# A change to a kernel

A Trainium2 kernel in Tile for eight cores. Each change is traced through the code before it is run; then its result is given, and at the end why.

## The inputs

From the reference program:

~~~python
kernel_name = 'mk_recurrent_d2_jaxref_r8_9585d6'
~~~

The reference program's inputs, by name, type and shape, before any split over the cores:

~~~text
L0_attn_x: bfloat16 [4, 512, 128]
L0_attn_Wq: bfloat16 [128, 1024]
L0_attn_Wk: bfloat16 [128, 1024]
L0_attn_Wv: bfloat16 [128, 1024]
L0_attn_Wo: bfloat16 [1024, 128]
L0_attn_betas: bfloat16 [1, 16, 1, 64]
L0_attn_memory0: bfloat16 [1, 16, 64, 64]
L0_attn_z0: bfloat16 [1, 16, 1, 64]
L0_ffn_Wr: bfloat16 [128, 8]
L0_ffn_Wg: bfloat16 [8, 128, 64]
L0_ffn_Wu: bfloat16 [8, 128, 64]
L0_ffn_Wd: bfloat16 [8, 64, 128]
L0_ffn_Sg: bfloat16 [128, 128]
L0_ffn_Su: bfloat16 [128, 128]
L0_ffn_Sd: bfloat16 [128, 128]
L0_ffn_expert_bias: bfloat16 [8]
L1_attn_Wq: bfloat16 [128, 128]
L1_attn_bq: bfloat16 [128]
L1_attn_Wk: bfloat16 [128, 128]
L1_attn_bk: bfloat16 [128]
L1_attn_Wv: bfloat16 [128, 128]
L1_attn_bv: bfloat16 [128]
L1_attn_Wo: bfloat16 [128, 128]
L1_attn_bo: bfloat16 [128]
L1_attn_phase_modulators: bfloat16 [16, 16]
L1_attn_interference_weights: bfloat16 [16]
L1_ffn_wg1: bfloat16 [128, 32]
L1_ffn_bg1: bfloat16 [32]
L1_ffn_wg2: bfloat16 [32, 8]
L1_ffn_w_in: bfloat16 [8, 128, 256]
L1_ffn_w_out: bfloat16 [8, 256, 128]
~~~

## The kernel

This version passes the check below. Parts that the changes do not touch are left out, as marked.

~~~python
import numpy as np
import ml_dtypes
import concourse.bass as bass
from concourse import mybir
BF = mybir.dt.bfloat16
F32 = mybir.dt.float32
I16 = mybir.dt.int16
I32 = mybir.dt.int32
ACTF = mybir.ActivationFunctionType
ALU = mybir.AluOpType
AX = mybir.AxisListType
ALL = ("core_a", "core_b", "hbm")
SCALE1 = float(1.0 / np.sqrt(8.0))
def input_shard_spec():
    return {
        "L0_attn_x": (("core_a", "core_b"), None, None),
        "L0_attn_betas": (None, "hbm", None, None),
        "L0_attn_memory0": (None, "hbm", None, None),
        "L0_attn_z0": (None, "hbm", None, None),
    }
def _consts():
    ident = np.eye(128)
    idx = np.arange(64)
    pos = (idx % 4) * 16 + idx // 4
    mb = np.where(pos[None, :] <= pos[:, None], 0.0, -1e30)
    maskb = np.concatenate([mb, mb], 0)
    e = np.eye(64)
    esel = np.block([[e, e], [e, e]])
    hm = np.kron(np.eye(8), np.ones((8, 16)))
    hmask = np.concatenate([hm, hm], 0)
    vm = np.kron(np.eye(8), np.ones((16, 8)))
    h8 = np.kron(np.eye(8), np.ones((16, 1)))
    selA = np.zeros((128, 128))
    selA[0, :64] = 1
    selA[1, 64:] = 1
    sele = np.zeros((128, 512))
    for k in range(8):
        sele[k, k * 64:(k + 1) * 64] = 1
    ones = np.ones((128, 128))
    negs = np.zeros((128, 128))
    negs[64:72, :] = -np.kron(np.eye(8), np.ones((1, 16)))
    cols = dict(ident=ident, maskb=maskb, esel=esel, hmask=hmask, vm=vm, h8=h8, selA=selA, sele=sele, ones=ones, negs=negs)
    off, parts, o = {}, [], 0
    for k, v in cols.items():
        off[k] = (o, v.shape[1])
        parts.append(v)
        o += v.shape[1]
    return off, np.concatenate(parts, 1)
def kernel(tc, ins, outs):
    nc = tc.nc
    V, S, G, P = nc.vector, nc.scalar, nc.gpsimd, nc.tensor
    out = outs[0]
    off, carr = _consts()
    NCC = carr.shape[1]
    ctab = nc.inline_tensor(carr.astype(ml_dtypes.bfloat16), name="ctab")
    id32t = nc.inline_tensor(np.eye(128, dtype=np.float32), name="id32t")
    pid = nc.partition_id()
    half = pid % 2
    bat = pid // 2
    import contextlib
    with contextlib.ExitStack() as es:
        cp = es.enter_context(tc.tile_pool(name="cp", bufs=1))
        def T(shape, dt=BF, name=None):
            return cp.tile(shape, dt, name=name)
# ... lines 65 to 75 left out
        nc.gpsimd.dma_start(out=id32[:], in_=id32t[:, :])
        def C(k):
            o, n = off[k]
            return ct[:, o:o + n]
# ... lines 80 to 92 left out
        bv4 = ins["L0_attn_betas"][:].rearrange("o (a q p) u v -> (o q) p a (u v)", a=2, q=2)
# ... lines 94 to 114 left out
        w1 = T([128, 4, 128], BF, "w1")
# ... lines 116 to 120 left out
        bvo = T([1, 2, 128], BF, "bvo")
# ... lines 122 to 137 left out
        xn1T = T([128, 256], BF, "xn1T")
        every = T([128, 8, 256], BF, "every")
        x1 = T([128, 2, 128], F32, "x1")
        g1s = T([128, 2, 128], F32, "g1s")
        epsb = T([128, 2], F32, "epsb")
        G.memset(epsb[:], -0.5)
        def layernorm(xin_ap, pool, name):
            st = pool.tile([128, 2, 6], F32, name=name + "st")
            mv = pool.tile([128, 2, 2], F32, name=name + "mv")
# ... lines 147 to 149 left out
            ve = pool.tile([128, 2], F32, name=name + "ve")
            V.tensor_scalar(ve[:], mv[:, :, 1], 1e-5, None, ALU.add)
            rs = pool.tile([128, 2], F32, name=name + "rs")
            G.tensor_tensor(rs[:], ve[:], epsb[:], ALU.pow)
            xn = pool.tile([128, 2, 128], F32, name=name + "xn")
# ... lines 155 to 157 left out
        with tc.tile_pool(name="l0", bufs=1) as lp, tc.tile_pool(name="l0p", bufs=3, space=bass.MemoryType.PSUM) as pp, \
                tc.tile_pool(name="l0q", bufs=2, space=bass.MemoryType.PSUM) as pq:
            def b2(shape=(128, 1024), dt=F32):
                return pp.tile(list(shape), dt, name="b2", tag="b2")
            def b1t(shape=(128, 512), dt=F32):
                return pq.tile(list(shape), dt, name="b1t", tag="b1t")
            xn = layernorm(xt[:], lp, "a")
            xT32 = lp.tile([128, 256], F32, name="xT32")
            xT = lp.tile([128, 256], BF, name="xT")
# ... lines 167 to 171 left out
            def tanh_gate(src, name):
                ps = b1t()
                P.matmul(ps[:, 0:256], C("selA")[0:2, :], src, start=True, stop=True)
                th = lp.tile([128, 256], F32, name=name + "t")
                S.activation(th[:], ps[:, 0:256], ACTF.Tanh, scale=0.5)
                return th
            th1 = tanh_gate(bet[:], "g1")
            gate = lp.tile([128, 4, 64], F32, name="gate")
            V.tensor_scalar(gate[:].rearrange("p a b -> p (a b)"), th1[:], 0.5, 0.5, ALU.mult, ALU.add)
            th2 = tanh_gate(bet2[:].rearrange("q p a v -> q (p a v)"), "g2")
            ig = lp.tile([128, 256], F32, name="ig")
            V.tensor_scalar(ig[:], th2[:], -0.5, 0.5, ALU.mult, ALU.add)
            xTv = xT[:].rearrange("d (q a n) -> d q a n", q=2, a=2)
            Qb = lp.tile([128, 16, 2, 64], BF, name="Qb")
            Kb = lp.tile([128, 16, 2, 64], BF, name="Kb")
            Vb = lp.tile([128, 16, 2, 64], BF, name="Vb")
            eq = lp.tile([128, 16, 2, 64], BF, name="eq")
            ek = lp.tile([128, 16, 2, 64], BF, name="ek")
            for wt, dst, ex in ((wq, Qb, eq), (wk, Kb, ek), (wv, Vb, None)):
                for ch in range(2):
# ... lines 192 to 197 left out
                    for q in range(2):
                        dv = dst[:, :, q].rearrange("p s (c t) -> p c s t", t=4)[:, ch * 8:(ch + 1) * 8]
                        V.tensor_copy(dv, psv[:, q])
                        if ex is not None:
                            S.activation(ex[:, :, q].rearrange("p s (c t) -> p c s t", t=4)[:, ch * 8:(ch + 1) * 8], psv[:, q], ACTF.Exp)
            def fl(t):
                return t[:].rearrange("p s q i -> p (s q i)")
            def flat4(t):
                return t[:].rearrange("p a b i -> p (a b i)")
            sq = lp.tile([128, 16, 2, 64], BF, name="sq")
            sk = lp.tile([128, 16, 2, 64], BF, name="sk")
            for src, ex, dst in ((Kb, ek, sk), (Qb, eq, sq)):
                V.tensor_scalar(fl(ex), fl(ex), 1.0, None, ALU.min)
                r = lp.tile([128, 2048], BF, name="relu", tag="relu", bufs=2)
                V.tensor_scalar(r[:], fl(src), 0.0, None, ALU.max)
                V.tensor_tensor(fl(dst), fl(ex), r[:], ALU.add)
            Pt = lp.tile([128, 2, 16, 64], BF, name="Pt")
            mx = lp.tile([128, 2, 16], F32, name="mx")
# ... lines 216 to 234 left out
            zs = lp.tile([128, 2, 16], F32, name="zs")
            V.tensor_reduce(zs[:], Pt[:], AX.X, ALU.add)
            rz = lp.tile([128, 2, 16], F32, name="rz")
            V.reciprocal(rz[:], zs[:])
            idb = C("ident")
            SK = lp.tile([128, 8, 2, 128], BF, name="SK")
            VV = lp.tile([128, 8, 2, 128], BF, name="VV")
            V2 = lp.tile([128, 8, 2, 128], BF, name="V2")
            PT = lp.tile([128, 2, 8, 128], BF, name="PT")
# ... lines 244 to 261 left out
            acc = lp.tile([128, 8, 4, 64], F32, name="acc")
            zk = lp.tile([128, 16, 2], F32, name="zk")
            V.tensor_reduce(zk[:], sk[:], AX.X, ALU.add)
            zacc = lp.tile([128, 8, 4], F32, name="zacc")
# ... lines 266 to 287 left out
            Mb = lp.tile([128, 8, 4, 64], BF, name="Mb")
            V.tensor_tensor(Mb[:], acc[:], gate[:].unsqueeze(1).to_broadcast([128, 8, 4, 64]), ALU.mult)
            Zb = lp.tile([128, 8, 4], BF, name="Zb")
            V.tensor_copy(Zb[:], zacc[:])
            sqv = sq[:].rearrange("p (s b) q i -> p q s b i", b=2)
            att = lp.tile([128, 2, 8, 2, 64], BF, name="att")
            at2 = lp.tile([128, 2, 8, 2, 64], BF, name="at2")
            for A in range(2):
# ... lines 296 to 304 left out
                rd = lp.tile([128, 16], F32, name="rd", tag="rd", bufs=2)
# ... lines 306 to 323 left out
            attT = lp.tile([128, 2, 16, 16, 4], BF, name="attT")
# ... lines 325 to 339 left out
            s0 = lp.tile([128, 2, 128], F32, name="s0")
            for q in range(2):
                V.tensor_copy(s0[:, q, :], so[q][:, 0:128])
            wr32 = lp.tile([128, 8], F32, name="wr32")
            V.tensor_copy(wr32[:], wr[:])
            eb32 = lp.tile([1, 8], F32, name="eb32")
            V.tensor_copy(eb32[:], eb[:])
            on32 = lp.tile([1, 128], F32, name="on32")
# ... lines 348 to 353 left out
            rwT = lp.tile([8, 2, 128], BF, name="rwT")
# ... lines 355 to 358 left out
            hT = lp.tile([128, 5, 256], BF, name="hT")
            for part in range(5):
# ... lines 361 to 366 left out
                th = lp.tile([128, 256], F32, name="th", tag="th", bufs=2)
                S.activation(th[:], pg[:, 0:256], ACTF.Tanh, scale=0.5)
                u1 = lp.tile([128, 256], F32, name="u1", tag="u1", bufs=2)
# ... lines 370 to 379 left out
            th = lp.tile([128, 256], F32, name="thy")
            S.activation(th[:], yp[:, 0:256], ACTF.Tanh, scale=0.25)
            g4 = lp.tile([128, 256], F32, name="g4")
            V.scalar_tensor_tensor(g4[:], th[:], 1.0, yp[:, 0:256], ALU.add, ALU.mult)
            sg = lp.tile([128, 256], F32, name="sg")
            V.scalar_tensor_tensor(sg[:], g4[:], 0.25, s0[:].rearrange("p a b -> p (a b)"), ALU.mult, ALU.mult)
            V.tensor_tensor(x1[:].rearrange("p a b -> p (a b)"), sg[:], xt[:].rearrange("p a b -> p (a b)"), ALU.add)
            xn2 = layernorm(x1[:], lp, "b")
            pt = b1t()
            for j in range(2):
                P.transpose(pt[:, j * 128:(j + 1) * 128], xn2[:, j, :], id32[:])
            V.tensor_copy(xn1T[:], pt[:, 0:256])
            x2T32 = T([128, 256], F32, "x2T32")
            S.copy(x2T32[:], pt[:, 0:256])
        xall = T([128, 2, 256], BF, "xall")
        with tc.collective(replica_groups=[list(range(8))], shared_outs=[every[:]], sems=1) as cc:
            (recv,) = cc.sems
            inc = cc.remote_dma_broadcast_einops(every[:], xn1T[:], remote_sem=recv, repeat="R p f -> S p R f")
            cc.wait_inc(recv, 16, acquire=[every[:]])
        V.tensor_copy(xall[:].unsqueeze(1), every[:].rearrange("p (b h) f -> p b h f", h=2)[:, bass.ds(bat, 1)])
        with tc.tile_pool(name="l1", bufs=1) as lp, tc.tile_pool(name="l1p", bufs=2, space=bass.MemoryType.PSUM) as pp, \
                tc.tile_pool(name="l1v", bufs=2, space=bass.MemoryType.PSUM) as pv, tc.tile_pool(name="l1c", bufs=1, space=bass.MemoryType.PSUM) as pc:
            def b2(shape=(128, 1024), dt=F32):
                return pp.tile(list(shape), dt, name="t2", tag="t2")
            def b1t(shape=(128, 512), dt=F32):
                return pv.tile(list(shape), dt, name="pvt", tag="pvt")
            wg132 = lp.tile([128, 32], F32, name="wg132")
            V.tensor_copy(wg132[:], wg1[:])
            wg232 = lp.tile([32, 8], F32, name="wg232")
            V.tensor_copy(wg232[:], wg2[:])
            bg32 = lp.tile([32, 1], F32, name="bg32")
            V.tensor_copy(bg32[:], bg1[:])
            pg = b1t()
            P.matmul(pg[0:32, 0:256], wg132[:], x2T32[:], start=True, stop=True)
            ghT = lp.tile([32, 256], F32, name="ghT")
            S.activation(ghT[:], pg[0:32, 0:256], ACTF.Gelu, bias=bg32[:])
            lg = b1t()
            for j in range(2):
                P.matmul(lg[:, j * 8:(j + 1) * 8], ghT[:, j * 128:(j + 1) * 128], wg232[:], start=True, stop=True)
            hT = lp.tile([128, 16, 256], BF, name="hT1")
            for n in range(4):
                ps = b2()
                for m in range(4):
                    e, j = divmod(n * 4 + m, 2)
                    P.matmul(ps[:, m * 256:(m + 1) * 256], win[:, e, j * 128:(j + 1) * 128], xn1T[:], start=True, stop=True)
                S.activation(hT[:, n * 4:(n + 1) * 4, :].rearrange("p a b -> p (a b)"), ps[:], ACTF.Gelu)
            gt = top2(nc, lp, lg[:, 0:16], False)
            yacc = lp.tile([128, 2, 128], F32, name="yacc")
            for j in range(2):
# ... lines 429 to 440 left out
            th = lp.tile([128, 256], F32, name="th1")
# ... lines 442 to 444 left out
            pmr = lp.tile([16, 2, 8, 16], BF, name="pmr")
            V.tensor_copy(pmr[:], pm[:].rearrange("w (g h) -> w g h", g=2).unsqueeze(3).to_broadcast([16, 2, 8, 16]))
            for g in range(2):
                P.matmul(pcm[:, g * 16:(g + 1) * 16], pmr[:, g].rearrange("w h k -> w (h k)"), C("ident")[0:16, 0:16], start=True, stop=True)
            P.matmul(pcm[:, 32:48], C("ones")[0:1, :], iw[:], start=True, stop=True)
            twopi = float(2 * np.pi)
            yv = lp.tile([128, 32], F32, name="yv")
            V.tensor_scalar(yv[:], pcm[:, 0:32], float(np.pi / 2), None, ALU.add)
            ki = lp.tile([128, 32], I32, name="ki")
            V.tensor_scalar(ki[:], yv[:], 1.0 / twopi, None, ALU.mult)
            kf = lp.tile([128, 32], F32, name="kf")
            V.tensor_copy(kf[:], ki[:])
            rr = lp.tile([128, 32], F32, name="rr")
            V.scalar_tensor_tensor(rr[:], kf[:], -twopi, yv[:], ALU.mult, ALU.add)
            hi = lp.tile([128, 32], F32, name="hi")
            V.tensor_scalar(hi[:], rr[:], float(np.pi), -twopi, ALU.is_gt, ALU.mult)
            V.tensor_tensor(rr[:], rr[:], hi[:], ALU.add)
            V.tensor_scalar(hi[:], rr[:], float(-np.pi), twopi, ALU.is_lt, ALU.mult)
            V.tensor_tensor(rr[:], rr[:], hi[:], ALU.add)
            V.tensor_scalar(rr[:], rr[:], 3.1415925, -3.1415925, ALU.min, ALU.max)
            cm = lp.tile([128, 32], F32, name="cm")
            S.activation(cm[:], rr[:], ACTF.Sin)
            cw = lp.tile([128, 2, 16], F32, name="cw")
            V.tensor_tensor(cw[:].rearrange("p a b -> p (a b)"), cm[:], cm[:], ALU.mult)
            iwb = lp.tile([128, 16], F32, name="iwb")
            V.tensor_scalar(iwb[:], pcm[:, 32:48], 1.0 / 16.0, None, ALU.mult)
            xa = xall[:].rearrange("p a b -> p (a b)")
            QA, KT, QBD, KA = [], [], [], []
            bqk = lp.tile([64, 2, 2], F32, name="bqk")
            V.tensor_copy(bqk[:], b1[:])
            for g in range(2):
                ps = b2()
                P.matmul(ps[0:64, 0:256], w1[:, 0, g * 64:(g + 1) * 64], xn1T[:], start=True, stop=True)
                P.matmul(ps[0:64, 512:1024], w1[:, 1, g * 64:(g + 1) * 64], xa, start=True, stop=True)
                qa = lp.tile([72, 256], BF, name="qa", tag="qa%d" % g)
                V.tensor_scalar(qa[0:64, :], ps[0:64, 0:256], bqk[:, g, 0:1], SCALE1, ALU.add, ALU.mult)
                kt = lp.tile([64, 512], BF, name="kt", tag="kt%d" % g)
                V.tensor_scalar(kt[:], ps[0:64, 512:1024], bqk[:, g, 1:2], None, ALU.add)
                qbd = lp.tile([64, 8, 256], BF, name="qbd", tag="qbd%d" % g)
                hm1 = C("hmask").rearrange("p (h k) -> p h k", k=16)[0:64, :, 0:1]
                V.tensor_tensor(qbd[:], qa[0:64, :].unsqueeze(1).to_broadcast([64, 8, 256]), hm1.to_broadcast([64, 8, 256]), ALU.mult)
                ka = lp.tile([72, 32, 8, 16], BF, name="ka", tag="ka%d" % g)
                G.tensor_copy(ka[64:72].rearrange("p s h k -> p s (h k)"), C("negs")[64:72, :].unsqueeze(1).to_broadcast([8, 32, 128]))
                for kq in range(4):
                    V.tensor_tensor(ka[0:64, kq * 8:(kq + 1) * 8], kt[:, kq * 128:(kq + 1) * 128].rearrange("p (s k) -> p s k", k=16).unsqueeze(2).to_broadcast([64, 8, 8, 16]),
                                    C("hmask")[0:64, :].rearrange("p (h k) -> p h k", k=16).unsqueeze(1).to_broadcast([64, 8, 8, 16]), ALU.mult)
                QA.append(qa); KT.append(kt); QBD.append(qbd); KA.append(ka)
            vbd = lp.tile([128, 2, 32, 8, 9], BF, name="vbd")
            for g in range(2):
                G.tensor_copy(vbd[:, g, :, :, 8], C("h8").unsqueeze(1).to_broadcast([128, 32, 8]))
            bv4 = lp.tile([1, 4, 128], BF, name="bv4")
            V.tensor_copy(bv4[:], bvo[:, 0:1, :].to_broadcast([1, 4, 128]))
            xrep = lp.tile([128, 32, 8, 16], BF, name="xrep")
            V.tensor_copy(xrep[:], xa.rearrange("p (s k) -> p s k", k=16).unsqueeze(2).to_broadcast([128, 32, 8, 16]))
            for n in range(4):
                ps = b2()
                for hb in range(2):
                    P.matmul(ps[:, hb * 512:(hb + 1) * 512], C("ones")[0:1, :], bv4[:].rearrange("p a b -> p (a b)"), start=True, stop=False, skip_group_check=True)
                for m in range(8):
                    ks = n * 8 + m
                    P.matmul(ps[:, m * 128:(m + 1) * 128], xrep[:, ks].rearrange("p h k -> p (h k)"), w1[:, 2, :], start=False, stop=True, skip_group_check=True)
                psv = ps[:].rearrange("p (m g h d) -> p m g h d", m=8, g=2, h=8)
                for g in range(2):
                    V.tensor_tensor(vbd[:, g, n * 8:(n + 1) * 8, :, 0:8], psv[:, :, g],
                                    C("vm").rearrange("p (h d) -> p h d", d=8).unsqueeze(1).to_broadcast([128, 8, 8, 8]), ALU.mult)
            mxt = lp.tile([128, 2, 16], F32, name="mxt")
            ofin = lp.tile([128, 2, 128], BF, name="ofin")
            for qb in range(2):
                comb = pc.tile([128, 512], F32, name="comb", tag="comb")
                for g in range(2):
                    for hp in range(4):
                        ps = b2()
                        for k in range(2):
                            P.matmul(ps[:, k * 512:(k + 1) * 512], QBD[g][:, hp * 2 + k, qb * 128:(qb + 1) * 128], KT[g][:], start=True, stop=True)
                        V.tensor_reduce(mxt[:, qb, g * 8 + hp * 2:g * 8 + hp * 2 + 2], ps[:].rearrange("p (k n) -> p k n", k=2), AX.X, ALU.max)
                    mxb = lp.tile([128, 8], BF, name="mxb", tag="mxb", bufs=2)
                    V.tensor_copy(mxb[:], mxt[:, qb, g * 8:(g + 1) * 8])
                    pm_ = b1t((128, 1024), BF)
                    P.transpose(pm_[64:72, 0:128], mxb[:], idb_l1(C))
                    V.tensor_copy(QA[g][64:72, qb * 128:(qb + 1) * 128], pm_[64:72, 0:128])
                    tt = lp.tile([128, 32, 128], BF, name="tt", tag="tt", bufs=2)
                    for n in range(4):
                        ps = b2()
                        for m in range(8):
                            ks = n * 8 + m
                            P.matmul(ps[:, m * 128:(m + 1) * 128], KA[g][:, ks].rearrange("p h k -> p (h k)"), QA[g][:, qb * 128:(qb + 1) * 128], start=True, stop=True)
                        V.tensor_copy(tt[:, n * 8:(n + 1) * 8, :].rearrange("p a b -> p (a b)"), ps[:])
                    for w4 in range(4):
                        po = b1t()
                        for w in range(4):
                            ww = w4 * 4 + w
                            pe = lp.tile([128, 32, 128], BF, name="pe", tag="pe", bufs=4)
                            S.activation(pe[:].rearrange("p a b -> p (a b)"), tt[:].rearrange("p a b -> p (a b)"), ACTF.Exp, scale=cw[:, g, ww:ww + 1])
                            for ks in range(32):
                                P.matmul(po[:, w * 72:(w + 1) * 72], pe[:, ks, :], vbd[:, g, ks].rearrange("p h d -> p (h d)"), start=(ks == 0), stop=(ks == 31))
                        pov = po[:, 0:288].rearrange("p (w h d) -> p w h d", w=4, h=8)
                        rzt = lp.tile([128, 4, 8], F32, name="rzt", tag="rzt", bufs=2)
                        V.reciprocal(rzt[:], pov[:, :, :, 8])
                        V.tensor_tensor(rzt[:], rzt[:], iwb[:, w4 * 4:(w4 + 1) * 4].unsqueeze(2).to_broadcast([128, 4, 8]), ALU.mult)
                        nrm = lp.tile([128, 4, 8, 8], BF, name="nrm", tag="nrm", bufs=2)
                        V.tensor_tensor(nrm[:], pov[:, :, :, 0:8], rzt[:].unsqueeze(3).to_broadcast([128, 4, 8, 8]), ALU.mult)
                        for w in range(4):
                            P.matmul(comb[g * 64:(g + 1) * 64, 0:128], nrm[:, w].rearrange("p h d -> p (h d)"), idb_l1(C), start=(w4 == 0 and w == 0), stop=(w4 == 3 and w == 3), skip_group_check=True)
                cT = lp.tile([128, 128], BF, name="cT", tag="cT", bufs=2)
                V.tensor_copy(cT[:], comb[:, 0:128])
                po = b1t()
                P.matmul(po[:, 0:128], C("ones")[0:1, :], bvo[:, 1, :], start=True, stop=False)
                P.matmul(po[:, 0:128], cT[:], w1[:, 3, :], start=False, stop=True)
                o1 = lp.tile([128, 128], F32, name="o1", tag="o1", bufs=2)
                V.scalar_tensor_tensor(o1[:], po[:, 0:128], 0.5, g1s[:, qb, :], ALU.mult, ALU.mult)
                V.tensor_tensor(ofin[:, qb, :], o1[:], x1[:, qb, :], ALU.add)
            fin = lp.tile([128, 8, 256], BF, name="fin")
            with tc.collective(replica_groups=[list(range(8))], shared_outs=[fin[:]], sems=1) as cc:
                (recv,) = cc.sems
                cc.remote_dma_broadcast_einops(fin[:], ofin[:].rearrange("p a b -> p (a b)"), remote_sem=recv, repeat="R p f -> S p R f")
                cc.wait_inc(recv, 16, acquire=[fin[:]])
            engs = (nc.sync, nc.scalar, nc.gpsimd)
            i = 0
            for r in range(8):
                b, hf = divmod(r, 2)
                ov = out[b].rearrange("(s l) d -> s l d", l=64)
                for A in range(2):
                    for q in range(2):
                        l0 = 32 * hf + 16 * A + 8 * q
                        engs[i % 2].dma_start(out=ov[:, l0:l0 + 8, :], in_=fin[A * 64:(A + 1) * 64, r, q * 128:(q + 1) * 128])
                        i += 1
def idb_l1(C):
    return C("ident")
def top2(nc, lp, lg, renorm):
    V, S = nc.vector, nc.scalar
    nm = "r" if renorm else "p"
    l = lp.tile([128, 2, 8], F32, name=nm + "lg")
    V.tensor_copy(l[:].rearrange("p a b -> p (a b)"), lg)
    m8 = lp.tile([128, 2, 8], F32, name=nm + "m8")
    rep = lp.tile([128, 2, 8], F32, name=nm + "rep")
    ex = lp.tile([128, 2, 8], F32, name=nm + "ex")
    sm = lp.tile([128, 2, 1], F32, name=nm + "sm")
    mk = lp.tile([128, 2, 8], F32, name=nm + "mk")
    rw = lp.tile([128, 2, 8], F32, name=nm + "rw")
    for j in range(2):
        V.max(m8[:, j, :], l[:, j, :])
    V.tensor_tensor(ex[:], l[:], m8[:, :, 0:1].to_broadcast([128, 2, 8]), ALU.subtract)
    exf = ex[:].rearrange("p a b -> p (a b)")
    S.activation(exf, exf, ACTF.Exp)
    V.tensor_tensor(mk[:], l[:], m8[:, :, 1:2].to_broadcast([128, 2, 8]), ALU.is_ge)
    if renorm:
        V.tensor_tensor(ex[:], ex[:], mk[:], ALU.mult)
        V.tensor_reduce(sm[:], ex[:], AX.X, ALU.add)
        V.reciprocal(sm[:], sm[:])
    else:
        V.tensor_reduce(sm[:], ex[:], AX.X, ALU.add)
        V.reciprocal(sm[:], sm[:])
        V.tensor_tensor(ex[:], ex[:], mk[:], ALU.mult)
    V.tensor_tensor(rw[:], ex[:], sm[:].to_broadcast([128, 2, 8]), ALU.mult)
    return rw
~~~

## The check

Each version is built for the chip and then run in the instruction-level simulator with its race detector on. The run must end, and the outputs must be finite and agree with the reference within bounds. A version can fail by a data race, a semaphore race, a deadlock, NaN or inf, wrong values, a read of memory that it has not written, or a refusal by the build. The simulator fills memory that was never written with NaN and refuses most reads of bytes that still belong to an earlier tile. Tile gives a tile its slot at its first write; tiles of one tag take their slots in the order in which the code first writes them, while other ready work may be reordered; a deadlock over slots is found when the kernel is built.

## Change 1, to the kernel above

~~~diff
--- before.py
+++ after.py
@@ -37,9 +37,14 @@
     for k in range(8):
         sele[k, k * 64:(k + 1) * 64] = 1
     ones = np.ones((128, 128))
+    sel8 = np.zeros((128, 8, 8, 16))
+    for m in range(8):
+        for k in range(16):
+            sel8[m * 16 + k, m, :, k] = 1
+    sel8 = sel8.reshape(128, 1024)
     negs = np.zeros((128, 128))
     negs[64:72, :] = -np.kron(np.eye(8), np.ones((1, 16)))
-    cols = dict(ident=ident, maskb=maskb, esel=esel, hmask=hmask, vm=vm, h8=h8, selA=selA, sele=sele, ones=ones, negs=negs)
+    cols = dict(ident=ident, maskb=maskb, esel=esel, hmask=hmask, vm=vm, h8=h8, selA=selA, sele=sele, ones=ones, negs=negs, sel8=sel8)
     off, parts, o = {}, [], 0
     for k, v in cols.items():
         off[k] = (o, v.shape[1])
@@ -398,11 +403,12 @@
             cc.wait_inc(recv, 16, acquire=[every[:]])
         V.tensor_copy(xall[:].unsqueeze(1), every[:].rearrange("p (b h) f -> p b h f", h=2)[:, bass.ds(bat, 1)])
         with tc.tile_pool(name="l1", bufs=1) as lp, tc.tile_pool(name="l1p", bufs=2, space=bass.MemoryType.PSUM) as pp, \
-                tc.tile_pool(name="l1v", bufs=2, space=bass.MemoryType.PSUM) as pv, tc.tile_pool(name="l1c", bufs=1, space=bass.MemoryType.PSUM) as pc:
+                tc.tile_pool(name="l1v", bufs=2, space=bass.MemoryType.PSUM) as pv, tc.tile_pool(name="l1c", bufs=1, space=bass.MemoryType.PSUM) as pc, \
+                tc.tile_pool(name="l1m", bufs=1, space=bass.MemoryType.PSUM) as pm_:
             def b2(shape=(128, 1024), dt=F32):
                 return pp.tile(list(shape), dt, name="t2", tag="t2")
             def b1t(shape=(128, 512), dt=F32):
-                return pv.tile(list(shape), dt, name="pvt", tag="pvt")
+                return pv.tile(list(shape), dt, name="po", tag="po")
             wg132 = lp.tile([128, 32], F32, name="wg132")
             V.tensor_copy(wg132[:], wg1[:])
             wg232 = lp.tile([32, 8], F32, name="wg232")
@@ -468,91 +474,221 @@
             V.tensor_tensor(cw[:].rearrange("p a b -> p (a b)"), cm[:], cm[:], ALU.mult)
             iwb = lp.tile([128, 16], F32, name="iwb")
             V.tensor_scalar(iwb[:], pcm[:, 32:48], 1.0 / 16.0, None, ALU.mult)
+            plan = Plan()
             xa = xall[:].rearrange("p a b -> p (a b)")
-            QA, KT, QBD, KA = [], [], [], []
+            U16 = mybir.dt.uint16
+            st = {}
             bqk = lp.tile([64, 2, 2], F32, name="bqk")
             V.tensor_copy(bqk[:], b1[:])
-            for g in range(2):
-                ps = b2()
-                P.matmul(ps[0:64, 0:256], w1[:, 0, g * 64:(g + 1) * 64], xn1T[:], start=True, stop=True)
-                P.matmul(ps[0:64, 512:1024], w1[:, 1, g * 64:(g + 1) * 64], xa, start=True, stop=True)
-                qa = lp.tile([72, 256], BF, name="qa", tag="qa%d" % g)
-                V.tensor_scalar(qa[0:64, :], ps[0:64, 0:256], bqk[:, g, 0:1], SCALE1, ALU.add, ALU.mult)
-                kt = lp.tile([64, 512], BF, name="kt", tag="kt%d" % g)
-                V.tensor_scalar(kt[:], ps[0:64, 512:1024], bqk[:, g, 1:2], None, ALU.add)
-                qbd = lp.tile([64, 8, 256], BF, name="qbd", tag="qbd%d" % g)
-                hm1 = C("hmask").rearrange("p (h k) -> p h k", k=16)[0:64, :, 0:1]
-                V.tensor_tensor(qbd[:], qa[0:64, :].unsqueeze(1).to_broadcast([64, 8, 256]), hm1.to_broadcast([64, 8, 256]), ALU.mult)
-                ka = lp.tile([72, 32, 8, 16], BF, name="ka", tag="ka%d" % g)
-                G.tensor_copy(ka[64:72].rearrange("p s h k -> p s (h k)"), C("negs")[64:72, :].unsqueeze(1).to_broadcast([8, 32, 128]))
-                for kq in range(4):
-                    V.tensor_tensor(ka[0:64, kq * 8:(kq + 1) * 8], kt[:, kq * 128:(kq + 1) * 128].rearrange("p (s k) -> p s k", k=16).unsqueeze(2).to_broadcast([64, 8, 8, 16]),
-                                    C("hmask")[0:64, :].rearrange("p (h k) -> p h k", k=16).unsqueeze(1).to_broadcast([64, 8, 8, 16]), ALU.mult)
-                QA.append(qa); KT.append(kt); QBD.append(qbd); KA.append(ka)
+            cwk = lp.tile([128, 2, 16], F32, name="cwk")
+            V.tensor_scalar(cwk[:].rearrange("p a b -> p (a b)"), cw[:].rearrange("p a b -> p (a b)"), float(128.0 / np.log(2.0)), None, ALU.mult)
+            bvr = lp.tile([1, 4, 128], BF, name="bvr")
+            V.tensor_copy(bvr[:], bvo[:, 0:1, :].to_broadcast([1, 4, 128]))
             vbd = lp.tile([128, 2, 32, 8, 9], BF, name="vbd")
+            vnat = lp.tile([128, 4, 128], BF, name="vnat")
             for g in range(2):
                 G.tensor_copy(vbd[:, g, :, :, 8], C("h8").unsqueeze(1).to_broadcast([128, 32, 8]))
-            bv4 = lp.tile([1, 4, 128], BF, name="bv4")
-            V.tensor_copy(bv4[:], bvo[:, 0:1, :].to_broadcast([1, 4, 128]))
-            xrep = lp.tile([128, 32, 8, 16], BF, name="xrep")
-            V.tensor_copy(xrep[:], xa.rearrange("p (s k) -> p s k", k=16).unsqueeze(2).to_broadcast([128, 32, 8, 16]))
+            QA = [lp.tile([72, 256], BF, name="qa%d" % g) for g in range(2)]
+            KT = [lp.tile([64, 512], BF, name="kt%d" % g) for g in range(2)]
+            QBD = [lp.tile([64, 2, 8, 128], BF, name="qbd%d" % g) for g in range(2)]
+            KA = [lp.tile([72, 32, 8, 16], BF, name="ka%d" % g) for g in range(2)]
+            for g in range(2):
+                G.tensor_copy(KA[g][64:72].rearrange("p s h k -> p s (h k)"), C("negs")[64:72, :].unsqueeze(1).to_broadcast([8, 32, 128]))
+            hmk = C("hmask").rearrange("p (h k) -> p h k", k=16)
+            chain = {"t2": [], "pe": None}
+            def t2op(pe_dur, pe_emit, dve_dur, dve_emit, deps, prio, dve="DVE"):
+                key = {}
+                d = list(deps)
+                if len(chain["t2"]) >= 2:
+                    d.append(chain["t2"][-2])
+                def pe():
+                    key["ps"] = b2()
+                    pe_emit(key["ps"])
+                a = plan.add("PE", pe_dur, pe, d, prio)
+                b = plan.add(dve, dve_dur, lambda: dve_emit(key["ps"]), [a], prio)
+                chain["t2"].append(b)
+                return b
+            prep = {}
+            for g in range(2):
+                base = -30000 + g * 12000
+                def pe(ps, g=g):
+                    P.matmul(ps[0:64, 0:256], w1[:, 0, g * 64:(g + 1) * 64], xn1T[:], start=True, stop=True)
+                    P.matmul(ps[0:64, 512:1024], w1[:, 1, g * 64:(g + 1) * 64], xa, start=True, stop=True)
+                def dv(ps, g=g):
+                    V.tensor_scalar(QA[g][0:64, :], ps[0:64, 0:256], bqk[:, g, 0:1], SCALE1, ALU.add, ALU.mult)
+                    V.tensor_scalar(KT[g][:], ps[0:64, 512:1024], bqk[:, g, 1:2], None, ALU.add)
+                kq = t2op(500, pe, 1000, dv, [], base)
+                for qb in range(2):
+                    def qbd(g=g, qb=qb):
+                        V.tensor_tensor(QBD[g][:, qb], QA[g][0:64, qb * 128:(qb + 1) * 128].unsqueeze(1).to_broadcast([64, 8, 128]),
+                                        hmk[0:64, :, 0:1].to_broadcast([64, 8, 128]), ALU.mult)
+                    prep["q", qb, g] = plan.add("DVE", 600, qbd, [kq], base + 1 + (0 if qb == 0 else 60000))
+                ka = []
+                for k in range(4):
+                    def kaf(g=g, k=k):
+                        V.tensor_tensor(KA[g][0:64, k * 8:(k + 1) * 8], KT[g][:, k * 128:(k + 1) * 128].rearrange("p (s k) -> p s k", k=16).unsqueeze(2).to_broadcast([64, 8, 8, 16]),
+                                        hmk[0:64].unsqueeze(1).to_broadcast([64, 8, 8, 16]), ALU.mult)
+                    ka.append(plan.add("DVE", 600, kaf, [kq], base + 300 + k))
+                prep["k", g] = ka
+                if g == 0:
+                    def pe(ps):
+                        P.matmul(ps[:, 0:512], C("ones")[0:1, :], bvr[:].rearrange("p a b -> p (a b)"), start=True, stop=False, skip_group_check=True)
+                        for m in range(4):
+                            P.matmul(ps[:, m * 128:(m + 1) * 128], xa[:, m * 128:(m + 1) * 128], w1[:, 2, :], start=False, stop=True, skip_group_check=True)
+                    vn = t2op(500, pe, 500, lambda ps: S.copy(vnat[:].rearrange("p a b -> p (a b)"), ps[:, 0:512]), [], base + 350, dve="ACT")
+            vmk = C("vm").rearrange("p (h d) -> p h d", d=8)
+            def vprep(prio):
+                for n in range(4):
+                    def pe(ps, n=n):
+                        for m in range(8):
+                            P.matmul(ps[:, m * 128:(m + 1) * 128], C("sel8")[:, m * 128:(m + 1) * 128], vnat[:, n, :], start=True, stop=True, skip_group_check=True)
+                    def dv(ps, n=n):
+                        psv = ps[:].rearrange("p (m g h d) -> p m g h d", m=8, g=2, h=8)
+                        for g in range(2):
+                            V.tensor_tensor(vbd[:, g, n * 8:(n + 1) * 8, :, 0:8], psv[:, :, g], vmk.unsqueeze(1).to_broadcast([128, 8, 8, 8]), ALU.mult)
+                    prep["v", n] = t2op(600, pe, 1200, dv, [vn], prio + n)
+            mxb = [lp.tile([128, 8], BF, name="mxb%d" % i) for i in range(2)]
+            ofin = lp.tile([128, 2, 128], BF, name="ofin")
+            SLABS = [(0, 0), (0, 1), (1, 0), (1, 1)]
+            TS = 40000.0
+            DVEPOS = [(3, 6, 9, 12), (2, 5, 8, 11, 14), (2, 5, 8, 11, 14), (2, 5, 8, 11, 14)]
+            tts, evacs = {}, {}
+            def slab_prep(n):
+                qb, g = SLABS[n]
+                dl = n * TS - 14000 if n else -20000
+                mx32 = lp.tile([128, 8], F32, name="mx32_%d" % n)
+                rs = []
+                for hp in range(4):
+                    def pe(ps, hp=hp):
+                        for k in range(2):
+                            P.matmul(ps[:, k * 512:(k + 1) * 512], QBD[g][:, qb, hp * 2 + k, :], KT[g][:], start=True, stop=True)
+                    def dv(ps, hp=hp):
+                        V.tensor_reduce(mx32[:, hp * 2:hp * 2 + 2], ps[:].rearrange("p (k n) -> p k n", k=2), AX.X, ALU.max)
+                    rs.append(t2op(550, pe, 1130, dv, [prep["q", qb, g]], dl + hp * 1200))
+                a = plan.add("DVE", 80, lambda: V.tensor_copy(mxb[n % 2][:], mx32[:]), rs, dl + 5000)
+                def tr():
+                    st["mx"] = pm_.tile([128, 1024], BF, name="msc", tag="msc")
+                    P.transpose(st["mx"][64:72, 0:128], mxb[n % 2][:], C("ident"))
+                b = plan.add("PE", 100, tr, [a], dl + 5100)
+                c = plan.add("DVE", 200, lambda: V.tensor_copy(QA[g][64:72, qb * 128:(qb + 1) * 128], st["mx"][64:72, 0:128]), [b], dl + 5200)
+                es_ = []
+                for k in range(4):
+                    def pe(ps, k=k):
+                        for m in range(8):
+                            P.matmul(ps[:, m * 128:(m + 1) * 128], KA[g][:, k * 8 + m].rearrange("p h k -> p (h k)"), QA[g][:, qb * 128:(qb + 1) * 128], start=True, stop=True)
+                    def dv(ps, k=k):
+                        if k == 0:
+                            tts[n] = lp.tile([128, 32, 128], BF, name="tt", tag="tt", bufs=2)
+                        V.tensor_copy(tts[n][:, k * 8:(k + 1) * 8, :].rearrange("p a b -> p (a b)"), ps[:])
+                    dp = [c, prep["k", g][k]]
+                    if n >= 2:
+                        dp.extend(lastu[n - 2])
+                    es_.append(t2op(700, pe, 1130, dv, dp, dl + 6000 + k * 1200))
+                evacs[n] = es_
+            lastu, PVs, ACTu, DVEu = {}, [], [], []
+            norms = []
+            def slab_units(n):
+                qb, g = SLABS[n]
+                for w in range(16):
+                    dl = n * TS + w * TS / 16
+                    key = {}
+                    if w in DVEPOS[n]:
+                        k = len(DVEu)
+                        dA = list(evacs[n]) + ([DVEu[k - 2]["p"]] if k >= 2 else [])
+                        def fA(w=w, key=key):
+                            key["i"] = lp.tile([128, 4096], U16, name="ei", tag="ei", bufs=2)
+                            G.tensor_scalar(key["i"][:], tts[n][:].rearrange("p a b -> p (a b)"), cwk[:, g, w:w + 1], 16256.0, ALU.mult, ALU.add)
+                        def fB(key=key):
+                            key["n"] = lp.tile([128, 4096], U16, name="en", tag="en", bufs=2)
+                            V.tensor_scalar(key["n"][:], key["i"][:], 127, None, ALU.bitwise_and)
+                        def fU(key=key):
+                            key["u"] = lp.tile([128, 4096], BF, name="eu", tag="eu", bufs=2)
+                            G.tensor_scalar(key["u"][:], key["n"][:], KAP, -128.0 * KAP, ALU.mult, ALU.add)
+                        def fV(key=key):
+                            V.tensor_tensor(key["u"][:], key["u"][:], key["n"][:], ALU.mult)
+                        def fP(key=key):
+                            key["pe"] = lp.tile([128, 32, 128], BF, name="ped", tag="ped", bufs=2)
+                            V.tensor_tensor(key["pe"][:].rearrange("p a b -> p (a b)").bitcast(U16), key["u"][:], key["i"][:], ALU.add)
+                        oA = plan.add("POOL", 3550, fA, dA, dl - 14000)
+                        oB = plan.add("DVE", 1130, fB, [oA], dl - 8000)
+                        oU = plan.add("POOL", 3550, fU, [oB], dl - 8000)
+                        oV = plan.add("DVE", 2200, fV, [oU], dl - 3000)
+                        dP = [oV] + ([DVEu[k - 2]["pv"]] if k >= 2 else [])
+                        oP = plan.add("DVE", 2200, fP, dP, dl - 2900)
+                        rec = {"p": oP}
+                        DVEu.append(rec)
+                        done = oP
+                        lastx = oA
+                    else:
+                        k = len(ACTu)
+                        def fE(w=w, key=key):
+                            key["pe"] = lp.tile([128, 32, 128], BF, name="pea", tag="pea", bufs=3)
+                            if n == 0 and w == 0:
+                                for q in range(4):
+                                    S.activation(key["pe"][:, q * 8:(q + 1) * 8, :].rearrange("p a b -> p (a b)"), tts[n][:, q * 8:(q + 1) * 8, :].rearrange("p a b -> p (a b)"), ACTF.Exp, scale=cw[:, g, w:w + 1])
+                            else:
+                                S.activation(key["pe"][:].rearrange("p a b -> p (a b)"), tts[n][:].rearrange("p a b -> p (a b)"), ACTF.Exp, scale=cw[:, g, w:w + 1])
+                        dE = list(evacs[n]) + ([ACTu[k - 3]["pv"]] if k >= 3 else [])
+                        done = plan.add("ACT", 3510, fE, dE, dl - 2000)
+                        rec = {}
+                        ACTu.append(rec)
+                        lastx = done
+                    lastu.setdefault(n, []).append(lastx)
+                    w4, wi = divmod(w, 4)
+                    dpv = [done] + ([PVs[-1]] if PVs else [prep["v", i] for i in range(4)])
+                    if wi == 0 and len(norms) >= 2:
+                        dpv.append(norms[-2])
+                    def fPV(w=w, wi=wi, key=key):
+                        if wi == 0:
+                            st["po"] = pv.tile([128, 512], F32, name="po", tag="po")
+                        po = st["po"]
+                        for ks in range(32):
+                            P.matmul(po[:, wi * 72:(wi + 1) * 72], key["pe"][:, ks, :], vbd[:, g, ks].rearrange("p h d -> p (h d)"), start=(ks == 0), stop=(ks == 31))
+                    rec["pv"] = plan.add("PE", 1950, fPV, dpv, dl)
+                    PVs.append(rec["pv"])
+                    if wi == 3:
+                        def fN(w4=w4, key=key):
+                            pov = st["po"][:, 0:288].rearrange("p (w h d) -> p w h d", w=4, h=8)
+                            rzt = lp.tile([128, 4, 8], F32, name="rzt", tag="rzt", bufs=2)
+                            V.reciprocal(rzt[:], pov[:, :, :, 8])
+                            V.tensor_tensor(rzt[:], rzt[:], iwb[:, w4 * 4:(w4 + 1) * 4].unsqueeze(2).to_broadcast([128, 4, 8]), ALU.mult)
+                            key["nrm"] = lp.tile([128, 4, 8, 8], BF, name="nrm", tag="nrm", bufs=2)
+                            V.tensor_tensor(key["nrm"][:], pov[:, :, :, 0:8], rzt[:].unsqueeze(3).to_broadcast([128, 4, 8, 8]), ALU.mult)
+                        oN = plan.add("DVE", 600, fN, [PVs[-1]], dl - 5000)
+                        norms.append(oN)
+                        def fC(w4=w4, key=key):
+                            if g == 0 and w4 == 0:
+                                st["comb"] = pc.tile([128, 512], F32, name="comb", tag="comb")
+                            for i in range(4):
+                                P.matmul(st["comb"][g * 64:(g + 1) * 64, 0:128], key["nrm"][:, i].rearrange("p h d -> p (h d)"), C("ident"), start=(w4 == 0 and i == 0), stop=(w4 == 3 and i == 3), skip_group_check=True)
+                        dC = [oN] + ([st["fin"]] if (g == 0 and w4 == 0 and "fin" in st) else [])
+                        oC = plan.add("PE", 250, fC, dC, dl)
+                        st["lastc"] = oC
+                if g == 1:
+                    key = {}
+                    def f1():
+                        key["cT"] = lp.tile([128, 128], BF, name="cT", tag="cT", bufs=2)
+                        V.tensor_copy(key["cT"][:], st["comb"][:, 0:128])
+                    o1 = plan.add("DVE", 200, f1, [st["lastc"]], dl)
+                    st["fin"] = o1
+                    def f2():
+                        key["po"] = pm_.tile([128, 512], F32, name="msc", tag="msc")
+                        P.matmul(key["po"][:, 0:128], C("ones")[0:1, :], bvo[:, 1, :], start=True, stop=False)
+                        P.matmul(key["po"][:, 0:128], key["cT"][:], w1[:, 3, :], start=False, stop=True)
+                    o2 = plan.add("PE", 150, f2, [o1], dl)
+                    def f3():
+                        o = lp.tile([128, 128], F32, name="o1", tag="o1", bufs=2)
+                        V.scalar_tensor_tensor(o[:], key["po"][:, 0:128], 0.5, g1s[:, qb, :], ALU.mult, ALU.mult)
+                        V.tensor_tensor(ofin[:, qb, :], o[:], x1[:, qb, :], ALU.add)
+                    plan.add("DVE", 400, f3, [o2], dl)
+            slab_prep(0)
+            vprep(-5000)
             for n in range(4):
-                ps = b2()
-                for hb in range(2):
-                    P.matmul(ps[:, hb * 512:(hb + 1) * 512], C("ones")[0:1, :], bv4[:].rearrange("p a b -> p (a b)"), start=True, stop=False, skip_group_check=True)
-                for m in range(8):
-                    ks = n * 8 + m
-                    P.matmul(ps[:, m * 128:(m + 1) * 128], xrep[:, ks].rearrange("p h k -> p (h k)"), w1[:, 2, :], start=False, stop=True, skip_group_check=True)
-                psv = ps[:].rearrange("p (m g h d) -> p m g h d", m=8, g=2, h=8)
-                for g in range(2):
-                    V.tensor_tensor(vbd[:, g, n * 8:(n + 1) * 8, :, 0:8], psv[:, :, g],
-                                    C("vm").rearrange("p (h d) -> p h d", d=8).unsqueeze(1).to_broadcast([128, 8, 8, 8]), ALU.mult)
-            mxt = lp.tile([128, 2, 16], F32, name="mxt")
-            ofin = lp.tile([128, 2, 128], BF, name="ofin")
-            for qb in range(2):
-                comb = pc.tile([128, 512], F32, name="comb", tag="comb")
-                for g in range(2):
-                    for hp in range(4):
-                        ps = b2()
-                        for k in range(2):
-                            P.matmul(ps[:, k * 512:(k + 1) * 512], QBD[g][:, hp * 2 + k, qb * 128:(qb + 1) * 128], KT[g][:], start=True, stop=True)
-                        V.tensor_reduce(mxt[:, qb, g * 8 + hp * 2:g * 8 + hp * 2 + 2], ps[:].rearrange("p (k n) -> p k n", k=2), AX.X, ALU.max)
-                    mxb = lp.tile([128, 8], BF, name="mxb", tag="mxb", bufs=2)
-                    V.tensor_copy(mxb[:], mxt[:, qb, g * 8:(g + 1) * 8])
-                    pm_ = b1t((128, 1024), BF)
-                    P.transpose(pm_[64:72, 0:128], mxb[:], idb_l1(C))
-                    V.tensor_copy(QA[g][64:72, qb * 128:(qb + 1) * 128], pm_[64:72, 0:128])
-                    tt = lp.tile([128, 32, 128], BF, name="tt", tag="tt", bufs=2)
-                    for n in range(4):
-                        ps = b2()
-                        for m in range(8):
-                            ks = n * 8 + m
-                            P.matmul(ps[:, m * 128:(m + 1) * 128], KA[g][:, ks].rearrange("p h k -> p (h k)"), QA[g][:, qb * 128:(qb + 1) * 128], start=True, stop=True)
-                        V.tensor_copy(tt[:, n * 8:(n + 1) * 8, :].rearrange("p a b -> p (a b)"), ps[:])
-                    for w4 in range(4):
-                        po = b1t()
-                        for w in range(4):
-                            ww = w4 * 4 + w
-                            pe = lp.tile([128, 32, 128], BF, name="pe", tag="pe", bufs=4)
-                            S.activation(pe[:].rearrange("p a b -> p (a b)"), tt[:].rearrange("p a b -> p (a b)"), ACTF.Exp, scale=cw[:, g, ww:ww + 1])
-                            for ks in range(32):
-                                P.matmul(po[:, w * 72:(w + 1) * 72], pe[:, ks, :], vbd[:, g, ks].rearrange("p h d -> p (h d)"), start=(ks == 0), stop=(ks == 31))
-                        pov = po[:, 0:288].rearrange("p (w h d) -> p w h d", w=4, h=8)
-                        rzt = lp.tile([128, 4, 8], F32, name="rzt", tag="rzt", bufs=2)
-                        V.reciprocal(rzt[:], pov[:, :, :, 8])
-                        V.tensor_tensor(rzt[:], rzt[:], iwb[:, w4 * 4:(w4 + 1) * 4].unsqueeze(2).to_broadcast([128, 4, 8]), ALU.mult)
-                        nrm = lp.tile([128, 4, 8, 8], BF, name="nrm", tag="nrm", bufs=2)
-                        V.tensor_tensor(nrm[:], pov[:, :, :, 0:8], rzt[:].unsqueeze(3).to_broadcast([128, 4, 8, 8]), ALU.mult)
-                        for w in range(4):
-                            P.matmul(comb[g * 64:(g + 1) * 64, 0:128], nrm[:, w].rearrange("p h d -> p (h d)"), idb_l1(C), start=(w4 == 0 and w == 0), stop=(w4 == 3 and w == 3), skip_group_check=True)
-                cT = lp.tile([128, 128], BF, name="cT", tag="cT", bufs=2)
-                V.tensor_copy(cT[:], comb[:, 0:128])
-                po = b1t()
-                P.matmul(po[:, 0:128], C("ones")[0:1, :], bvo[:, 1, :], start=True, stop=False)
-                P.matmul(po[:, 0:128], cT[:], w1[:, 3, :], start=False, stop=True)
-                o1 = lp.tile([128, 128], F32, name="o1", tag="o1", bufs=2)
-                V.scalar_tensor_tensor(o1[:], po[:, 0:128], 0.5, g1s[:, qb, :], ALU.mult, ALU.mult)
-                V.tensor_tensor(ofin[:, qb, :], o1[:], x1[:, qb, :], ALU.add)
+                if n < 3:
+                    slab_prep(n + 1)
+                slab_units(n)
+            with tc.manual_schedule(engines={mybir.EngineType.PE, mybir.EngineType.Activation, mybir.EngineType.DVE, mybir.EngineType.Pool}):
+                plan.run()
             fin = lp.tile([128, 8, 256], BF, name="fin")
             with tc.collective(replica_groups=[list(range(8))], shared_outs=[fin[:]], sems=1) as cc:
                 (recv,) = cc.sems
@@ -568,8 +704,33 @@
                         l0 = 32 * hf + 16 * A + 8 * q
                         engs[i % 2].dma_start(out=ov[:, l0:l0 + 8, :], in_=fin[A * 64:(A + 1) * 64, r, q * 128:(q + 1) * 128])
                         i += 1
-def idb_l1(C):
-    return C("ident")
+KAP = 0.3333 / 128.0
+class Plan:
+    def __init__(self):
+        self.ops = []
+    def add(self, eng, dur, emit, deps, prio):
+        self.ops.append((eng, dur, emit, [d for d in deps], prio))
+        return len(self.ops) - 1
+    def run(self):
+        ops = self.ops
+        done, free, left, order = {}, {}, set(range(len(ops))), []
+        while left:
+            best = None
+            for i in left:
+                eng, dur, _, deps, prio = ops[i]
+                if any(d not in done for d in deps):
+                    continue
+                t = max([free.get(eng, 0.0)] + [done[d] + 150 for d in deps])
+                key = (max(t, free.get(eng, 0.0) + 100), prio, i)
+                if best is None or key < best[0]:
+                    best = (key, i, t)
+            _, i, t = best
+            left.remove(i)
+            done[i] = t + ops[i][1]
+            free[ops[i][0]] = done[i]
+            order.append((t, i))
+        for _, i in sorted(order):
+            ops[i][2]()
 def top2(nc, lp, lg, renorm):
     V, S = nc.vector, nc.scalar
     nm = "r" if renorm else "p"
~~~

### Trace

1. Hunks in order.
 - `_consts` adds `sel8`, 1024 bf16 columns, to `ct`.
 - The layer-1 pools gain PSUM pool `l1m` (bufs=1), and `b1t` moves from tag `pvt` to `po`.
 - The attention body becomes closures put into `Plan`: tags `t2`, `po`, `comb`, `msc` in PSUM; `tt`, `ei`, `en`, `eu`, `ped`, `pea`, `rzt`, `nrm`, `cT`, `o1` in SBUF; the dict `st` carries tiles between closures.
 - The last hunk adds `Plan`, whose `run` emits by simulated start time, and `KAP`; `idb_l1` goes.

2. Space. PSUM: `t2` is 2 × 4 KiB = 4 banks, `po` 2, `comb` 1, `msc` 1, so 8 of 8. The line that makes `pcm` is left out; a tag of its own there would exceed this, which cannot be decided from the print. SBUF: `ei`, `en`, `eu`, `ped` are 16 KiB each, `pea` 24, `tt` 16, `KA` 16, `QBD` 8, `vbd` 9, `hT` 8. That is 145 KiB before the small tiles, and the visible persistent tiles are tens of KiB below the rest. No overflow shows.

3. Does `sel8` spread V rightly? Row m*16+k of block m has ones at (h, k) for each h. So output partition h*16+k receives `vnat[m*16+k, n]`, token n*128+m*16+k, the key that `xrep[:, n*8+m]` gave. The bias enters once through `bvr` with start=True over the bank, then the four matmuls add. This agrees with the old values.

4. Is the bit-built exp sound? `fA` forms 16256 + 128·log2(e)·cw·tt as uint16. `fB` keeps the low 7 bits n. `fU` and `fV` form KAP·n·(n−128), which is −10.67 at n=64. `fP` adds it to the bits: 1.5 becomes about 1.417 against 1.414. Scores have the maximum subtracted, so values stay at or below about 16256. GpSimd touches only SBUF here. Numerically this is a close approximation.

5. Does emission keep dependencies? An op starts no earlier than its deps' end plus 150, and `sorted(order)` sorts by start, so every listed dep is emitted first. What remains is dependencies that the lists omit, and Python state shared through `st` and `tts`.

6. `t2`: each PE op lists `chain["t2"][-2]`, so the even and the odd chain each hold one tile, two in all, for bufs=2. `ei`: `fA` k lists `DVEu[k - 2]["p"]`, the last reader. `en` and `eu` follow from that. `ped` lists the PV of k−2, `pea` the PV of k−3 with bufs=3. `tt` for n ≥ 2 lists `lastu[n - 2]`. At each first write the needed releases are already emitted, so these tags hold no slot cycle.

7. `st["mx"]`: the next `tr` needs maxima chained through both parities behind the evacuations, which list `c`. So `c` has read `mx` before it is rebound. `st["comb"]`: the rebinding `fC` lists `st["fin"]`, the `f1` that copies `comb`. Both are guarded.

8. `st["po"]`: `fPV` at wi == 0 rebinds it, `st["po"] = pv.tile(...)`. `fN` looks it up only when emitted: `pov = st["po"][:, 0:288]`. Can the next group's first PV be emitted before this group's `fN`? That PV lists its exp, `PVs[-1]`, and `norms[-2]`. With norms 0..j existing, group j+1 has `norms[-2]` = norm j−1. So norm j is not among its deps; the two-slot rule is kept, but the name is not protected. `fN` binds nothing at creation: its defaults are `w4` and `key` only.

9. Timing in the plan. Let T be the end of a group's last PV. Norm j starts at max(DVE free, T+150). The next PV starts at max(T+150, exp end+150) when norm j−1 is done and PE takes no other op first. On a tie the norm's lower index is emitted first. If DVE is running anything at T+150, PE takes no other op first and the exp is already finished, the PV comes first.

10. First group, slab 0, evacuations ending at 0. ACT runs w=0, 1, 2 over 150–10680 and w=4 to 14190. Unit w=3 goes through Pool (A0 to 3700, A1 to 7250, U0 to 10800) and DVE (V0 to 13150, P0 to 15500), so PV3 is about 15650–17600. The exp of w=4 waits ready and PV4 starts at 17750. Norm 0 is ready at 17750 too. V1 runs about 15500–17700, so if no other prep work fills DVE this is a bare tie, which the norm wins.

11. Later groups. DVEPOS gives slabs 1–3 five units, so DVE carries 5 × (1130+2200+2200) = 27650, plus about 9000 of prep and 2400 of norms for a middle slab, some 39000 against about 11 × 3510 = 38600 on ACT. DVE is busy nearly throughout. At w=7→8 the next unit is a DVE one, buffered by `ped`; at w=11→12 the last is a DVE unit and the next an ACT exp held in `pea`. In such boundaries the PV can go at T+150 while norm j sits behind a 1130–2200 op. There are 15 boundaries where a next group exists, and every one must have the norm start no later than that PV. One miss is enough.

12. Effect of a miss: `fN` takes the new `po`, of which only columns 0:72 are written. `V.reciprocal(rzt[:], pov[:, :, :, 8])` reads columns 80..., 152..., 224... in three more w blocks, which still hold an earlier `po` tile's bytes or nothing. The program order places this read before the PVs that would write them, so no semaphore repairs it.

13. Weighing. Slots, arithmetic and the other `st` entries close. The rebinding of `st["po"]` has no dep on norm j, and with DVE nearly full some boundary is very likely to emit the PV first, which makes a read of bytes not written in that tile. The remaining doubts are the exact plan times and the unprinted `pcm` tile. Forecast: refused read in `fN`.

Verdict before the run: it reads memory that it has not written, or goes out of bounds (chance of passing: 17 in 100).

### Result

The version read memory that it had not written, or went out of bounds.

~~~text
concourse.bass_interp.WorkerFailure: Worker process crashed during simulation: 1 (exit code 1), 2 (exit code 1), 3 (exit code 1), 4 (exit code 1), 5 (exit code 1), 6 (exit code 1), 7 (exit code 1), 8 (exit code 1)
Worker 1 raised RuntimeError: Attempt to read data for psum tensor po_1886 (id: 83) accessed memory that's potentially conflicting with
- po_1526 (line 643, id: 72)
(The other workers' errors are in this exception's `raised`, and on stderr.)
~~~

## Trying a fix

Steps 8 and 12 found this fault: `po_1886` (id 83) is the newer tile to which `fN` resolves `st["po"]`; `po_1526` (id 72, line 643) still owns bytes there. Each norm must keep its own group's tile, so `fPV` stores it in the `key` that `fN` receives.

~~~diff
--- before.py
+++ after.py
@@ -642,5 +642,5 @@
                         if wi == 0:
                             st["po"] = pv.tile([128, 512], F32, name="po", tag="po")
-                        po = st["po"]
+                        po = key["po"] = st["po"]
                         for ks in range(32):
                             P.matmul(po[:, wi * 72:(wi + 1) * 72], key["pe"][:, ks, :], vbd[:, g, ks].rearrange("p h d -> p (h d)"), start=(ks == 0), stop=(ks == 31))
@@ -649,5 +649,5 @@
                     if wi == 3:
                         def fN(w4=w4, key=key):
-                            pov = st["po"][:, 0:288].rearrange("p (w h d) -> p w h d", w=4, h=8)
+                            pov = key["po"][:, 0:288].rearrange("p (w h d) -> p w h d", w=4, h=8)
                             rzt = lp.tile([128, 4, 8], F32, name="rzt", tag="rzt", bufs=2)
                             V.reciprocal(rzt[:], pov[:, :, :, 8])
~~~

The PV chain emits a group's fourth `fPV` before the next group rebinds `st["po"]`, and that closure shares `key` with `fN`. Two slots suffice, since group j+2 lists norm j. Plan order and space stay unchanged. The remaining risk is a fault hidden behind the early stop, such as the order of `comb` or `nrm` closures, or the accuracy of the bit-built exp; both look sound. Chance of passing: 85 in 100.

The patched version passed the check.

The run confirms that keeping each group's tile in `key` is enough: the read is no longer refused, and the outputs agree with the reference in the simulator; the patched version was not run on a chip. The patch cures the fault and gives up no overlap and no part of the change. Adding `norms[-1]` to the deps of a group's first PV would also protect the name, but would order that PV behind the norm.

## Why change 1 failed

A name that a closure looks up at emission means whatever was bound last, so each rebinding must follow the last reader of the old binding, or the reader must hold its own reference. Before the change, `po = b1t()` and the norm that reads it stood in one loop body, and program order kept them together.

The rule comes from the message and the code. On a chip the normalisation would divide by another group's sums or stale PSUM, so the normalised values would be wrong (not run).

The trace in hindsight. The forecast before the first run was right. Step 8 decided it: `norms[-2]` protects only the slot, not the name. Step 12 followed that to the refused read, and its columns 80, 152 and 224 recount correctly as 72+8, 144+8 and 216+8.

Steps 10 and 11 rested on estimated plan times; the result settles that at least one boundary emits the PV first, though not which. The patched version keeps the pools, so the doubt in step 2 over the unprinted `pcm` tile closes for this check, and step 6's finding of no slot cycle stands. Step 4's approximation also stays there and meets the bounds.

To carry over. When straight-line code becomes closures that a planner reorders, check for each shared name looked up at emission that every rebinding comes after the last reader of the old binding, or that the reader holds its own reference, as in the patch; a dependency that frees the slot does not by itself protect the name.
